# A change to a kernel

A Trainium2 kernel in raw Bass. Each change is traced through the code before it is run; then its result is given, and at the end why.

## The inputs

The reference program's inputs, by name, type and shape:

~~~text
x: float32 [32, 128, 128]
ctx_1024: float32 [32, 77, 128]
mask_BxSxS2_ik0: int32 [32, 128, 77]
mask_1x1xSxS2_ik0: int32 [1, 1, 128, 77]
L0_xattn_Wq: float32 [128, 1024]
L0_xattn_Wk: float32 [128, 1024]
L0_xattn_Wv: float32 [128, 1024]
L0_xattn_Wo: float32 [1024, 128]
L0_ffn_kernel: float32 [128, 128]
L0_ffn_bias: float32 [128]
L0_ffn_a: float32 [128, 16]
L0_ffn_b: float32 [16, 128]
L1_xattn_Wq_w: float32 [128, 128]
L1_xattn_Wq_b: float32 [128]
L1_xattn_Wk_w: float32 [128, 128]
L1_xattn_Wk_b: float32 [128]
L1_xattn_Wv_w: float32 [128, 128]
L1_xattn_Wv_b: float32 [128]
L1_xattn_Wo_w: float32 [128, 128]
L1_xattn_Wo_b: float32 [128]
L1_ffn_w_gate: float32 [512, 128]
L1_ffn_w_up: float32 [512, 128]
L1_ffn_w_down: float32 [128, 512]
~~~

## The kernel

This version passes the check below. Parts that the changes do not touch are left out, as marked.

~~~python
import math
from contextlib import ExitStack
import numpy as np
import concourse.bass as bass
from concourse import mybir
ALU = mybir.AluOpType
ACT = mybir.ActivationFunctionType
F32 = mybir.dt.float32
BF16 = mybir.dt.bfloat16
F32R = mybir.dt.float32r
I32 = mybir.dt.int32
AX = mybir.AxisListType.X
R_ADD = bass.bass_isa.ReduceOp.add
R_MAX = bass.bass_isa.ReduceOp.max
B, S, D, KL = 32, 128, 128, 77
# ... lines 16 to 23 left out
CROW = 96
# ... lines 25 to 29 left out
VT = 5
RING = 5
def constants():
# ... lines 33 to 51 left out
    rows = np.arange(128)
    blk = (rows[:, None] // DK1 % 8 == np.arange(8)[None, :]).astype(np.float32)
    half = (rows[:, None] // 64 == np.arange(2)[None, :]).astype(np.float32)
    eighth = ((rows[:, None] // RPAD == np.arange(8)[None, :]) & (rows[:, None] % RPAD < KR)).astype(np.float32)
    return {
        "c_rope": rope, "c_id": np.eye(128, dtype=np.float32), "c_idb": bits(np.eye(128)),
        "c_fold0": bits(fold0), "c_fold1": bits(fold1),
        "c_blocks": np.concatenate([blk, half, eighth], 1),
# ... lines 60 to 67 left out
class Steps:
    def __init__(self, engine, sem):
        self.engine, self.sem, self.n, self.base = engine, sem, 0, 0
# ... lines 71 to 78 left out
    def enter(self, i, first, per):
        self.before, self.per = self.n, per
        self.base, self.n = i * per + (self.before - first * per), 0
# ... lines 82 to 86 left out
    row = lambda name: t[name].rearrange("(a d) -> a d", a=1).broadcast_to([S, D])
# ... lines 88 to 105 left out
class FfnWeights:
    def __init__(self, nc, ctx, t):
# ... lines 108 to 111 left out
        self.row_max, self.turned, self.lora_sbuf, self.lora_done, self.ready = (
            ctx.enter_context(nc.semaphore("f0_" + n))
# ... lines 114 to 143 left out
class Layer1Start:
    def __init__(self, nc, ctx, t):
        sb = lambda name, shape, dt: ctx.enter_context(nc.sbuf_tensor("s1_" + name, shape, dt))
        sem = lambda name: ctx.enter_context(nc.semaphore("s1_" + name))
# ... lines 148 to 184 left out
    def rows(self, dve, steps, p):
# ... lines 186 to 193 left out
    def bias(self, pool, p, bias, ready):
        pool.wait_ge(*ready)
        pool.wait_ge(self.xhat_ready, p + 1)
        rows = self.t["x"][:, bass.ds(2 * p, 2), :]
        self.nc.gpsimd.tensor_tensor(rows, rows, bias[:].broadcast_to([S, 2, D]), ALU.add).then_inc(self.bias_added, 1)
class LastFfnFront:
    G = 4
    def __init__(self, nc, ctx, t):
        sb = lambda name, shape, dt: ctx.enter_context(nc.sbuf_tensor("f1_" + name, shape, dt))
        sem = lambda name: ctx.enter_context(nc.semaphore("f1_" + name))
# ... lines 204 to 311 left out
    def rows(self, pe, g, bank):
# ... lines 313 to 320 left out
def layer0_attention(nc, ctx, t):
    sb = lambda name, shape, dt: ctx.enter_context(nc.sbuf_tensor("a0_" + name, shape, dt))
    sem = lambda name: ctx.enter_context(nc.semaphore("a0_" + name))
# ... lines 324 to 371 left out
    bank = t["bank"]
# ... lines 373 to 381 left out
    a_full, a_free = [sem(f"a_full{i}") for i in range(2)], [sem(f"a_free{i}") for i in range(2)]
# ... lines 383 to 386 left out
    weights_split, keys_split, values_split, hi_ready = (sem(n) for n in ("weights_split", "keys_split", "values_split", "hi_ready"))
    dve_step, pool_step = sem("dve_step"), sem("pool_step")
    first_turned = sem("first_turned")
    t["first_free"], t["first_added"], t["first_scores"] = a_free, out_added, s_full
    X_CHUNKS = 8
    Q_GROUPS = 4
    VALUE_SLOT = {0: (1,), **{8 * o + 1: (VT * o + 2,) for o in range(B // 8)}, **{8 * o + 3: (VT * o + 3,) for o in range(B // 8)},
                  **{8 * o + 5: (VT * o + 4,) for o in range(B // 8)},
                  **{8 * o - 1: (VT * o, VT * o + 1) for o in range(1, B // 8)}}
    KEY_TASKS = [(0, 2 * h, 2 * h + 2, 2 * i, 2 * i + 2) for h in range(2) for i in range(4)]
    KEY_TASKS += [(q, 0, 4, i, i + 1) for q in range(1, B // 4) for i in range(TILES)]
    KEYS = {0: ((), (), range(4, 6), range(6, 8)), 1: (range(8, 9), range(9, 10), range(10, 12), range(12, 14)),
            2: (range(14, 16), (), (), ())}
# ... lines 400 to 407 stand in the diff
        return VALUE_SLOT.get(b, ())[:1]
    def later_values(b):
        return VALUE_SLOT.get(b, ())[1:]
    def pa_tasks():
        yield from ([("X", 0)] + [("Q", 0, k) for k in range(4)] + [("V", 0, 0)] + [("K", n) for n in range(4)]
                    + [("V", 0, 1), ("C",), ("X", 1), ("T", 0), ("S", 0)])
        for b in range(B):
            p = b // 2
            lead, second, middle, late = ([("K", n) for n in some] for some in keys_at(b))
            first_half, second_half = ([("V", u, half) for u in ahead_values(b)] for half in range(2))
            later_first, later_second = ([("V", u, half) for u in later_values(b)] for half in range(2))
# ... lines 419 to 434 stand in the diff
        TASK[name] = (i % 2, count[i % 2])
        count[i % 2] += 1
    t["first_tasks"] = count
    HI = {name: i + 1 for i, name in enumerate(name for name in TASK if name[0] in "XC")}
    MADE, WHOLE = (1,), (2, 3)
    def keys_roped(n):
        return n if n <= 2 else max(2, n - 2)
    def empty(engine, name):
        engine.wait_ge(a_free[TASK[name][0]], TASK[name][1])
        return pa[TASK[name][0]]
    def full(engine, name):
        engine.wait_ge(a_full[TASK[name][0]], TASK[name][1] + 1)
        return pa[TASK[name][0]]
    def read(engine, name):
        engine.wait_ge(a_free[TASK[name][0]], TASK[name][1] + 1)
# ... lines 450 to 458 left out
    def context_task(c, i):
        return next(name for name in TASK if name[0] in "XC" and (c, i) in contexts_of(name))
# ... lines 461 to 472 left out
        return min(128, 8 * KL - 128 * (u % VT))
    def pieces(u):
        r, end, out = 128 * (u % VT), 128 * (u % VT) + value_rows(u), []
        while r < end:
            stop = min(end, (r // KL + 1) * KL)
            out.append((8 * (u // VT) + r // KL, r % KL, r - 128 * (u % VT), stop - r))
            r = stop
        return out
    def placed(u):
        return 16 * sum(len(pieces(v)) for v in range(u % 4, u + 1, 4))
    def tiles_of(b):
        first = VT * (b // 8)
        return [u for u in range(first, first + VT) if any(piece[0] == b for piece in pieces(u))]
# ... lines 486 to 499 stand in the diff
    PV_GROUPS = ((0, 1), (2, 3), ())
    VW = DK0 + 1
    HALVES = (slice(0, S // 2), slice(S // 2, S))
    def slots(slot):
        for b in range(B):
            slot(b, b // 2, b // 2 % 2, b % 2, b < B - 2)
    def more_pre(p):
        return p + 2 < PAIRS
    def pair(p, n):
        return p == n
    def last_pair(p):
        return p == PAIRS - 1
    def x_chunk(i):
        rows = slice(B // X_CHUNKS * i, B // X_CHUNKS * (i + 1))
        return x[:, rows, :], t["x_dram"][rows].rearrange("b s d -> s b d")
    def sync(sp, second):
        def load_mask(p):
            sp.dma_start(mask_in[p % 2][:], t["mask0"][2 * p:2 * p + 2].rearrange("b s k -> s b k")).then_inc(masks_in[p % 2], 16)
        def load_context(c, parts=(0, 1)):
            rows = t["ctx"].rearrange("b k d -> (b k) d")
            if 0 in parts:
                sp.dma_start(ctx_in[c % 2][:, 0:2, :], rows[QK * c:QK * c + 256].rearrange("(i r) d -> r i d", r=128)).then_inc(
                    contexts_in[c % 2], 16)
            if 1 in parts:
                sp.dma_start(ctx_in[c % 2][0:QK - 256, 2, :], rows[QK * c + 256:QK * c + QK]).then_inc(
                    contexts_in[c % 2] if c > 0 else context_end_in, 16)
        def place_values(u):
            for half in range(2):
                read(sp, ("V", u, half))
# ... lines 529 to 568 left out
    def gpsimd(pool, second):
# ... lines 570 to 583 left out
        def rope_turn(p, P, k):
            if pair(p, 0) and k == 3:
# ... lines 586 to 590 left out
            made = pair(p, 0) and k == 3
# ... lines 592 to 595 left out
        def rope_keys(n):
            q, first, end, lo, hi = KEY_TASKS[n]
# ... lines 598 to 605 left out
            nc.gpsimd.tensor_tensor(kr[q % 2][:, lo:hi, first:end, :].rearrange("p i j s -> p i (j s)"), view(k_straight[n % 3]),
# ... lines 607 to 614 left out
        def slot(b, p, P, j, more):
            lead, second_keys, middle, late = keys_at(b)
            if j == 0:
                if more_pre(p):
                    pre(p + 2)
                for n in lead:
# ... lines 621 to 624 left out
                for n in middle:
# ... lines 626 to 628 left out
                for n in late[:1]:
# ... lines 630 to 632 left out
                for n in late[1:]:
                    rope_keys(n)
            else:
                for n in (*lead, *second_keys, *middle, *late):
                    rope_keys(n)
            if j == 1 and pair(p, PAIRS - 2):
                t["start"].deviation(pool, 0)
        slots(slot)
    def vector(dve, second):
        steps = Steps(dve, dve_step)
        def masks(p, P):
            dve.wait_ge(masks_in[P], 16 * (p // 2) + 16)
            if p > 1:
                full(dve, ("T", 2 * p - 3))
# ... lines 647 to 674 left out
        def split_turned(name):
            dve.wait_ge(hi_ready, HI[name])
            bank = pa[TASK[name][0]]
# ... lines 678 to 687 left out
            last.then_inc(a_free[TASK[name][0]], 1)
        def rope_queries(p, P, k):
# ... lines 690 to 694 left out
            nc.vector.stream_shuffle(turned[k % 3][:], pv,
                                     mask=[lane ^ 1 for lane in range(32)]).then_inc(a_free[TASK["Q", p, k][0]], 1)
        def rope_keys(n):
# ... lines 698 to 702 left out
            nc.vector.stream_shuffle(k_turned[n % 3], pv,
                                     mask=[lane ^ 1 for lane in range(32)]).then_inc(a_free[TASK["K", n][0]], 1)
        def turn_first(name, out, straight_out, temporary, pv, sine, cosine):
            bk = TASK[name][0]
            steps.did(nc.vector.tensor_tensor(straight_out, pv, cosine, ALU.mult))
            nc.vector.tensor_tensor(temporary, pv, sine, ALU.mult).then_inc(a_free[bk], 1)
# ... lines 709 to 724 left out
        def whole_keys(n):
# ... lines 726 to 737 left out
            nc.vector.tensor_tensor(out, view(bank[:, 0:QK]), view(turned_keys), ALU.subtract).then_inc(
                a_free[TASK[name][0]], 1)
        def maxima(b, P, j):
            for m in range(3):
                bk = SM_BANK[m]
                dve.wait_ge(s_full[bk], SM_COUNT[m](b) + 1)
                n, first = len(SM_HEADS[m]), CROW + SM_HEADS[m][0]
                if m < 2:
                    rows = am[P][:, j, first:first + 2 * n - 1:2]
                else:
                    rows = am[P][:, j, first:first + 4].rearrange("p (i e) -> p e i", e=2)
                nc.vector.tensor_reduce(rows, ps[bk][:, 0:n * KL].rearrange("p (h k) -> p h k", k=KL),
# ... lines 750 to 787 left out
        dve.wait_ge(keys_split, 1)
        nc.vector.tensor_tensor(wk_lo[:], wk[:], wk_hi[:].bitcast(F32), ALU.subtract).then_inc(keys_split, 1)
# ... lines 790 to 793 left out
        def slot(b, p, P, j, more):
            first = b == 0
            lead, second_keys, middle, late = keys_at(b)
            if j == 0 and last_pair(p):
                t["start"].rows(dve, steps, 0)
                t["ffn_weights"].quantise(dve, steps, pa[0])
                next(second)
# ... lines 801 to 803 left out
                next(second)
                normalise(b)
            elif j == 0:
                if more_pre(p):
                    statistics(p + 2)
                for n in lead:
                    rope_keys(n)
                rope_queries(p + 1, 1 - P, 0)
                if not first:
                    residual(b - 1)
                rope_queries(p + 1, 1 - P, 1)
                for n in middle:
                    rope_keys(n)
                rope_queries(p + 1, 1 - P, 2)
                maxima(b + 1, P, 1)
                for n in late[:1]:
                    rope_keys(n)
                rope_queries(p + 1, 1 - P, 3)
                for n in late[1:]:
                    rope_keys(n)
                normalise(b)
# ... lines 825 to 836 stand in the diff
                if more_pre(p) and lead:
                    split_turned(("X", p + 2))
                if more:
                    maxima(b + 1, 1 - P, 0)
                if more_pre(p) and not lead:
                    split_turned(("X", p + 2))
                for n in late:
                    rope_keys(n)
                normalise(b)
                if pair(p, PAIRS - 2):
                    t["start"].statistics(steps, 0)
                    t["ffn_weights"].row_maxima(dve)
                    t["start"].masks(dve, steps)
        slots(slot)
        next(second)
        residual(B - 1)
    def scalar(act, second):
# ... lines 854 to 873 left out
        def values_in(u, half):
            bank = full(act, ("V", u, half))
            if u > 1:
                act.wait_ge(values_in_place[(u - 2) % 4], placed(u - 2))
            n = value_rows(u)
            nc.scalar.copy(stage[u % 2].rearrange("p (h d) -> p h d", h=H0)[0:n, 8 * half:8 * half + 8, 0:DK0],
                           bank[0:n, :].rearrange("p (h d) -> p h d", d=DK0)).then_inc(a_free[TASK["V", u, half][0]], 1)
        def cast_queries(p, P, k):
            act.wait_ge(roped, Q_GROUPS * p + k + 1)
            nc.scalar.copy(qb[P][:, 2 * k:2 * k + 2], qr[P][:, 2 * k:2 * k + 2]).then_inc(queries_cast, 1)
        def cast_keys(b):
            act.wait_ge(k_roped, keys_roped(keys_of(b)))
            if b < 4:
                for n in WHOLE:
# ... lines 888 to 894 stand in the diff
            nc.scalar.copy(fold[:], ps[0][:].bitcast(BF16)[0:FOLD, 0:S]).then_inc(s_free[0], 1)
        def exps(b, gs):
            for g in gs:
                if g == 3 and b < B - 2:
                    nc.scalar.activation(probs[:, 12:16, :],
                                         full(act, ("S", b))[0:KL, :].rearrange("p (h s) -> p h s", s=S),
                                         ACT.Exp).then_inc(a_free[TASK["S", b][0]], 1)
                    continue
                act.wait_ge(s_full[ST_BANK[g]], ST_COUNT[g](b) + 1)
                nc.scalar.activation(probs[:, 4 * g:4 * g + 4, :],
                                     ps[ST_BANK[g]][0:KL, :].rearrange("p (h s) -> p h s", s=S),
                                     ACT.Exp).then_inc(s_free[ST_BANK[g]], 1)
        def turned_out(b, r):
            act.wait_ge(turned_full, 2 * b + r + 1)
            nc.scalar.copy(oTn[:, 4 * r:4 * r + 4, :],
                           po[r][:].rearrange("p (t s) -> p t s", s=S)).then_inc(turned_in, 1)
# ... lines 911 to 917 left out
        transposed(("X", 0))
        act.wait_ge(weights_in, WEIGHTS)
        nc.scalar.copy(wv_hi[:], wv[:]).then_inc(values_split, 1)
        values_in(0, 0)
        for k in range(Q_GROUPS):
            cast_queries(0, 0, k)
        values_in(0, 1)
        nc.scalar.copy(wk_hi[:], wk[:]).then_inc(keys_split, 1)
        cast_keys(0)
        transposed(("C",))
        transposed(("X", 1))
        fold_in(0)
        def slot(b, p, P, j, more):
# ... lines 931 to 940 stand in the diff
                exps(b, (0, 1))
                turned_out(b - 1, 0)
                turned_out(b - 1, 1)
                exps(b, (2, 3))
                next(second)
            else:
                exps(b, (3, 0, 1, 2))
                if j == 0:
# ... lines 949 to 974 stand in the diff
                        values_in(u, 0)
                    if more_pre(p):
                        transposed(("X", p + 2))
# ... lines 978 to 988 stand in the diff
    def tensor(pe, second):
        def transposes(name):
            if name[0] == "X":
                pe.wait_ge(xhat_ready, name[1] + 1)
            for c, i in contexts_of(name):
                if c == 0 and i == 2:
                    pe.wait_ge(context_end_in, 16)
                else:
                    pe.wait_ge(contexts_in[c % 2], 32 * (c // 2) + (32 if c % 2 else 16))
            bank, at = empty(pe, name), 0
            if name[0] == "X":
                at = 2 * S
                for j in range(2):
# ... lines 1002 to 1006 left out
            last.then_inc(a_full[TASK[name][0]], 1)
# ... lines 1008 to 1011 left out
        def project_queries(p, ks):
            for k in ks:
                if k == 0:
                    read(pe, ("X", p))
                bank = empty(pe, ("Q", p, k))
                for i in range(2):
                    cols = slice(256 * k + 128 * i, 256 * k + 128 * i + 128)
                    last = split_product(bank[:, 256 * i:256 * i + 256], wq_hi[:, cols], wq_lo[:, cols], xT_hi[:], xT_lo[:])
                last.then_inc(a_full[TASK["Q", p, k][0]], 1)
        def project_first_keys(n):
# ... lines 1022 to 1025 left out
            last.then_inc(a_full[TASK["K", n][0]], 1)
        def project_keys(n):
            q, first, end, lo, hi = KEY_TASKS[n]
            for i in range(3):
                if 128 * i < KL * end:
                    read(pe, context_task(q, i))
            bank, wide = empty(pe, ("K", n)), KL * (end - first)
            some = slice(q % 2 * QK + KL * first, q % 2 * QK + KL * end)
            for i in range(lo, hi):
                cols = slice(128 * i, 128 * i + 128)
                last = split_product(bank[:, wide * (i - lo):wide * (i - lo) + wide], wk_hi[:, cols], wk_lo[:, cols],
                                     ctxT_hi[:, some], ctxT_lo[:, some])
            last.then_inc(a_full[TASK["K", n][0]], 1)
        def project_values(u, half):
            first, n = 128 * (u % VT), value_rows(u)
            for q in range(2):
                for i in range(3):
                    if first < q * QK + 128 * i + rows_of(i) and q * QK + 128 * i < first + n:
                        read(pe, context_task(2 * (u // VT) + q, i))
            rows, cols = slice(first, first + n), slice(512 * half, 512 * half + 512)
            bank = empty(pe, ("V", u, half))
            split_product(bank[0:n, :], ctxT_hi[:, rows], ctxT_lo[:, rows], wv_hi[:, cols],
                          wv_lo[:, cols]).then_inc(a_full[TASK["V", u, half][0]], 1)
        def score_maxima(b, P, j):
            pe.wait_ge(masks_made, b // 2 + 1)
            for m in (2, 0, 1):
                bk, n = SM_BANK[m], len(SM_HEADS[m])
                pe.wait_ge(s_free[bk], SM_COUNT[m](b))
                nc.tensor.matmul(ps[bk][:, 0:n * KL].rearrange("p (h k) -> p h k", k=KL), t["identb"][:],
                                 am[P][:, j:j + 1, 0:KL].broadcast_to([S, n, KL]), start=True, stop=False,
                                 skip_group_check=True)
            pe.wait_ge(cast_done, b + 1)
            pe.wait_ge(queries_cast, Q_GROUPS * (b // 2 + 1))
            for m, i in SM_ORDER:
                h = SM_HEADS[m][i]
                e = 64 * (h % 2)
                if (m, i) == (2, 2):
                    pe.wait_ge(half_done, b + 1)
                last = nc.tensor.matmul(ps[SM_BANK[m]][:, i * KL:i * KL + KL], qb[P][e:e + 64, h // 2, j, :],
                                        kb[b % 2][e:e + 64, h // 2, :], start=False, stop=True, skip_group_check=True)
                if (m, i) == (2, 1):
                    last.then_inc(half_done, 1)
                if i == len(SM_HEADS[m]) - 1:
                    last.then_inc(s_full[SM_BANK[m]], 1)
        def turn_maxima(b, P, j):
# ... lines 1071 to 1077 stand in the diff
            nc.tensor.transpose(ps[0][:].bitcast(BF16)[0:FOLD, 0:S], am[P][:, j, :], t["identb"][:]).then_inc(s_full[0], 1)
        def scores(b, P, j, half):
            pair = (2 * half, 2 * half + 1)
            for g in pair:
                pe.wait_ge(s_free[ST_BANK[g]], ST_COUNT[g](b))
            for i in range(4):
                for g in pair:
                    h = ST_HEADS[g][i]
# ... lines 1086 to 1092 stand in the diff
                last.then_inc(s_full[ST_BANK[g]], 1)
        def all_scores(b, P, j):
            banks = [ps[0], ps[1], ps[2], None]
            for pair in ((2, 1), (0, 3)):
                for g in pair:
                    if g == 3:
                        banks[3] = empty(pe, ("S", b))
                    else:
                        pe.wait_ge(s_free[ST_BANK[g]], ST_COUNT[g](b))
                for i in range(4):
                    for g in pair:
                        h = ST_HEADS[g][i]
                        e = 64 * (h % 2)
                        nc.tensor.matmul(banks[g][0:KL, i * S:(i + 1) * S], kr[b // 4 % 2][e:e + 64, h // 2, b % 4, :],
                                         qr[P][e:e + 64, h // 2, j, :], start=i == 0, stop=False, skip_group_check=True)
        def all_folds(b):
            pe.wait_ge(a_free[TASK["T", b][0]], TASK["T", b][1] + 1)
            banks = (ps[0], ps[1], ps[2], pa[TASK["S", b][0]])
            for g in (3, 0, 1, 2):
# ... lines 1112 to 1114 left out
                last.then_inc(a_full[TASK["S", b][0]] if g == 3 else s_full[ST_BANK[g]], 1)
        def values(b, P, j, r):
# ... lines 1117 to 1119 left out
            for g in PV_GROUPS[r]:
                if g == 3 and b < B - 2:
                    read(pe, ("S", b))
                else:
                    pe.wait_ge(s_free[ST_BANK[g]], ST_COUNT[g](b) + 1)
            if r == 2 and not (isinstance(b, int) and b == 0):
                pe.wait_ge(out_added, b)
            for i, h in enumerate(PV_HEADS[r]):
                for rows in HALVES:
                    last = nc.tensor.matmul(po[r][rows, VW * i:VW * (i + 1)], probs[:, PROBS_SLOT[h], rows], vs[b % RING][:, h, :],
# ... lines 1130 to 1142 left out
        def out_projection(b):
            for i in range(TILES):
                if i % 4 == 0:
                    pe.wait_ge(turned_in, 2 * b + i // 4 + 1)
                last = nc.tensor.matmul(po[2][:, 0:D], oTn[:, i, :], wo[:, i, :], start=i == 0, stop=i == TILES - 1)
            last.then_inc(out_full, 1)
# ... lines 1149 to 1157 left out
        project_queries(0, (0, 1))
        idle_products(5)
        project_queries(0, (2,))
        idle_products(6)
        project_queries(0, (3,))
# ... lines 1163 to 1165 left out
        project_values(0, 0)
# ... lines 1167 to 1170 left out
        project_first_keys(2)
        idle_products(6)
        project_first_keys(3)
        idle_products(6)
        project_values(0, 1)
        idle_products(22)
        score_maxima(0, 0, 0)
        transposes(("C",))
        transposes(("X", 1))
        idle_products(6)
        all_scores(0, 0, 0)
        turn_maxima(0, 0, 0)
        def slot(b, p, P, j, more):
# ... lines 1184 to 1196 stand in the diff
                next(second)
                for r in range(3):
                    values(b, P, j, r)
            elif j == 0:
                all_folds(b)
                for n in lead:
                    project_keys(n)
                project_queries(p + 1, (0,))
# ... lines 1205 to 1222 stand in the diff
                for n in late[1:]:
                    project_keys(n)
                for r in range(3):
                    values(b, P, j, r)
                all_scores(b + 1, P, 1)
                turn_maxima(b + 1, P, 1)
# ... lines 1229 to 1236 stand in the diff
                for r in range(3):
                    values(b, P, j, r)
                next(second)
# ... lines 1240 to 1259 stand in the diff
                if more_pre(p):
                    transposes(("X", p + 2))
                score_maxima(b + 1, 1 - P, 0)
                for u in later_values(b):
                    project_values(u, 1)
                for n in late:
                    project_keys(n)
                for r in range(3):
# ... lines 1268 to 1273 stand in the diff
        next(second)
        out_projection(B - 1)
    return dict(sync=sync, gpsimd=gpsimd, vector=vector, scalar=scalar, tensor=tensor)
def layer1_attention(nc, ctx, t):
    sb = lambda name, shape, dt: ctx.enter_context(nc.sbuf_tensor("a1_" + name, shape, dt))
    sem = lambda name: ctx.enter_context(nc.semaphore("a1_" + name))
    x, bank = t["x"], t["bank"]
    wq, wk, wv, wo, bq, bk, bv, bo, fold_w, blocks = (
        t["a1"][n] for n in ("wq", "wk", "wv", "wo", "bq", "bk", "bv", "bo", "fold_w", "blocks"))
    start = t["start"]
    am, ampad, am_halves, kept_row, masks_ready = start.am, start.ampad, start.am_halves, start.kept_row, start.masks_ready
    spent = t["spent"]
    kept_all, xhat = part(spent["wq"], 0, [128, 2, S]), part(spent["wq"], 256, [S, 2, D])
# ... lines 1287 to 1329 left out
    def pairs_loop(engine, slot, steps=None, per=0):
# ... lines 1331 to 1333 left out
        with engine.Fori(2, PAIRS // 2 - 1) as i:
            if steps:
                steps.enter(i, 2, per)
            for half in range(2):
                for j in range(2):
                    slot(4 * i + 2 * half + j, 2 * i + half, half, j, True, i - 1, i - 2)
# ... lines 1340 to 1346 left out
    def pair(p, n):
# ... lines 1348 to 1364 left out
    def sync(sp, third):
# ... lines 1366 to 1375 left out
        yield
    def gpsimd(pool, third):
# ... lines 1378 to 1393 left out
        def out_bias(p):
            pool.wait_ge(setup, 3)
            pool.wait_ge(xhat_ready, p + 1)
            rows = x[:, bass.ds(2 * p, 2), :]
            nc.gpsimd.tensor_tensor(rows, rows, bo[:].broadcast_to([S, 2, D]), ALU.add).then_inc(bias_added, 1)
# ... lines 1399 to 1439 left out
        yield
    def vector(dve, third):
# ... lines 1442 to 1462 left out
        def queries(p, P):
# ... lines 1464 to 1483 left out
        def ffn_residual(p):
            dve.wait_ge(f_product, p + 1)
            dve.wait_ge(start.bias_added, p + 1)
            rows = x[:, bass.ds(2 * p, 2), :]
            nc.vector.tensor_tensor(rows, pm[:, 0:2 * D].rearrange("p (j d) -> p j d", d=D), rows, ALU.add).then_inc(f_done, 1)
# ... lines 1489 to 1493 left out
        yield
# ... lines 1495 to 1497 left out
        yield
        normalised_rows(0)
        start.rows(dve, steps, 1)
        yield
        ffn_residual(1)
        statistics(1)
        queries(0, 0)
        yield
        maxima(0)
        yield
        normalised_rows(1)
        def slot(b, p, P, j, more, g, prev):
            first = isinstance(b, int) and b == 0
            if not first:
# ... lines 1512 to 1526 left out
            if j == 0 and more_pre(p):
                start.rows(dve, steps, p + 2)
            if pair(p, 0):
                for n in (0, 1) if j == 0 else (2,):
                    front.weight_sum(dve, steps, n)
            if pair(p, 1) and j == 0:
                front.weight_steps(dve, steps, pm)
            if pair(p, PAIRS - 2):
                front.quantise_weight(steps, j)
            if pair(p, PAIRS - 1) and j == 0:
                front.quantise_weight(steps, 2)
            if pair(p, PAIRS - 1) and j == 1:
                front.weighted_steps(steps, 0, B - 2 * front.G)
            if not first:
# ... lines 1541 to 1550 left out
            if pair(p, PAIRS - 1) and j == 1:
                front.row_steps(steps, PAIRS // 2 - 2)
                front.gather(steps, PAIRS // 2 - 1, (0, 1, 2))
            if j == 0 and more:
                queries(p + 1, 1 - P)
# ... lines 1556 to 1559 left out
    def scalar(act, third):
# ... lines 1561 to 1574 left out
        def values_in(p):
            act.wait_ge(values_full, p + 1)
            act.wait_ge(vals_ready, 2 * p)
            nc.scalar.copy(vtmp[:].rearrange("p j m d -> p (j m d)"), pa[:]).then_inc(vals_in, 1)
        def cast_queries(p, P):
            act.wait_ge(q_ready, p + 1)
            nc.scalar.copy(q1b[P][:], q1[P][:])
# ... lines 1582 to 1587 left out
        def exps(b):
            for g in (2, 0, 1):
                act.wait_ge(s_full[g], b + 1)
                n = 4 if g < 2 else 2
                nc.scalar.activation(probs[:, 4 * g:4 * g + n, :], SCORES[g].rearrange("p (t s) -> p t s", s=S),
                                     ACT.Exp).then_inc(s_free[g], 1)
        def turned_out(b):
            act.wait_ge(o_full[1], 2 * b + 1)
            nc.scalar.copy(outT[:], TURNED).then_inc(o_free[1], 1)
# ... lines 1597 to 1603 left out
        yield
# ... lines 1605 to 1608 left out
        cast_queries(0, 0)
        cast_keys(0, 0, 0)
        yield
        values_in(0)
        cast_keys(0, 0, 1)
        def slot(b, p, P, j, more, g, prev):
            first = isinstance(b, int) and b == 0
# ... lines 1616 to 1620 left out
            if not first:
                turned_out(b - 1)
            exps(b)
            if j == 0:
                if more_pre(p):
                    ffn_turned(p + 2)
                if more:
                    keys_in(p + 1)
                    repeat_context(p + 1)
                    cast_queries(p + 1, 1 - P)
            if turn(P, j, prev, 1):
                front.round_rows(act, prev, (0, 1))
            if j == 1 and more:
                values_in(p + 1)
# ... lines 1635 to 1640 left out
            if pair(p, PAIRS - 1) and j == 0:
                front.copy_weight(act, 0, pm)
                front.copy_weight(act, 1, pa)
            if pair(p, PAIRS - 1) and j == 1:
# ... lines 1645 to 1649 left out
        turned_out(B - 1)
    def tensor(pe, third):
# ... lines 1652 to 1673 left out
        def score_maxima(b, p, P, j, first):
            pe.wait_ge(maxima_ready, b)
            if not first:
                out_projection(b - 2)
            pe.wait_ge(s_free[2], b)
            nc.tensor.matmul(pr[:, 0:256].rearrange("p (h k) -> p h k", k=RPAD), t["identb"][:],
                             ampad[:, KM:KP].rearrange("p (a k) -> p a k", a=1).broadcast_to([S, H1, RPAD]),
                             start=True, stop=False, skip_group_check=True)
            for rows, i, mask, to in MASK_TILES:
                nc.tensor.matmul(px[i][to, :].rearrange("p (h k) -> p h k", k=KM), t["identb"][rows, rows],
                                 mask[rows, 0:KM].rearrange("p (a k) -> p a k", a=1).broadcast_to([S // 2, 8, KM]),
                                 start=True, stop=False, skip_group_check=True)
            pe.wait_ge(cast_done[j], p + 1)
            lo, hi = FEATURES
            nc.tensor.matmul(pr[:, 0:128], q1b[P][lo, j, :], keysb[P][lo, j, 512:640],
                             start=False, stop=True, skip_group_check=True).then_inc(half_done, 1)
            nc.tensor.matmul(px[1][:], q1b[P][hi, j, :], keysb[P][hi, j, 0:512],
                             start=False, stop=True, skip_group_check=True).then_inc(x_full[1], 1)
            nc.tensor.matmul(px[0][:], q1b[P][lo, j, :], keysb[P][lo, j, 0:512],
                             start=False, stop=True, skip_group_check=True).then_inc(x_full[0], 1)
            pe.wait_ge(half_done, 2 * b + 1)
            nc.tensor.matmul(pr[:, 128:256], q1b[P][hi, j, :], keysb[P][hi, j, 512:640],
                             start=False, stop=True, skip_group_check=True).then_inc(x_full[2], 1)
# ... lines 1697 to 1700 left out
        def scores(b, P, j):
            for g in (2, 1, 0):
                pe.wait_ge(s_free[g], b)
            def score(g, i, half, tile, first):
                return nc.tensor.matmul(SCORES[g][:, i * S:(i + 1) * S], keys[P][FEATURES[half], j, 128 * tile:128 * tile + 128],
                                        q1[P][FEATURES[half], j, :], start=first, stop=False, skip_group_check=True)
            score(2, 0, 0, 4, True).then_inc(half_done, 1)
            for i in range(3):
                score(1, i, 1, i, i == 0)
                score(0, i, 0, i, i == 0)
            pe.wait_ge(half_done, 2 * b + 2)
            score(2, 1, 1, 4, False)
            score(0, 3, 0, 3, False)
            score(1, 3, 1, 3, False)
        def folds(b):
            pe.wait_ge(fold_ready, b + 1)
            for g in (2, 0, 1):
                tiles = range(4 * g, 4 * g + (4 if g < 2 else 2))
                for tile in tiles:
                    last = nc.tensor.matmul(SCORES[g][:, (tile % 4) * S:(tile % 4 + 1) * S], fold_w[:, tile, :], fold[:],
                                            start=False, stop=True, skip_group_check=True)
                last.then_inc(s_full[g], 1)
        def values(b, p, P, j):
# ... lines 1724 to 1728 left out
            for tile in range(8):
                if tile % 4 == 0:
                    pe.wait_ge(s_free[tile // 4], b + 1)
                for rows in HALVES:
                    nc.tensor.matmul(po[rows, 2 * N * tile:2 * N * (tile + 1)], probs[:, tile, rows],
# ... lines 1734 to 1736 left out
            for r in range(2):
                for rows in HALVES:
                    last = nc.tensor.matmul(po[rows, 8 * N * r:8 * N * (r + 1)], probs[:, 8 + r, rows],
# ... lines 1740 to 1746 left out
        def out_projection(b):
            pe.wait_ge(o_free[1], 2 * b + 1)
            nc.tensor.matmul(PROJECTED, outT[:], wo[:], start=True, stop=True).then_inc(o_full[1], 1)
# ... lines 1750 to 1766 left out
        yield
        pe.wait_ge(fold_set, 1)
        ffn_turn(0)
        yield
        pe.wait_ge(ffn_ready, 1)
        ffn_project(0)
        yield
        pe.wait_ge(first_free[0], t["first_tasks"][0])
        transposes(0, 0)
        ffn_turn(1)
        yield
        queries_keys(0)
        ffn_project(1)
        yield
        values_rows(0)
        yield
# ... lines 1783 to 1795 stand in the diff
                score_maxima(b + 1, p, P, 1, first)
            elif more:
                score_maxima(b + 1, p + 1, 1 - P, 0, False)
            else:
                out_projection(b - 1)
            if pair(p, 1) and j == 0:
                pe.wait_ge(front.means_read, 1)
            if j == 0 and more_pre(p):
                ffn_turn(p + 2)
            if j == 0 and more:
                queries_keys(p + 1)
            if j == 1 and more:
                values_rows(p + 1)
            if pair(p, PAIRS - 1) and j == 0:
# ... lines 1810 to 1812 left out
            if pair(p, PAIRS - 1) and j == 1:
                front.turn_weight(pe, 2, pa)
            values(b, p, P, j)
            if pair(p, 0) and j == 1:
                pe.wait_ge(f_done, 3)
                front.turn_sums(pe, pm)
            if back(P, j, prev):
                pe.wait_ge(f_done, p + 3 if more_pre(p) else PAIRS)
                front.rows(pe, prev, pm)
# ... lines 1822 to 1828 left out
        out_projection(B - 1)
    return dict(sync=sync, gpsimd=gpsimd, vector=vector, scalar=scalar, tensor=tensor)
def layer1_ffn(nc, ctx, t):
    sb = lambda name, shape, dt: ctx.enter_context(nc.sbuf_tensor("f1_" + name, shape, dt))
    sem = lambda name: ctx.enter_context(nc.semaphore("f1_" + name))
    x, bank = t["x"], t["bank"]
# ... lines 1835 to 1859 left out
    def sync(sp):
# ... lines 1861 to 1869 left out
        yield
    def gpsimd(pool):
# ... lines 1872 to 1879 left out
        def add_rows(u):
            pool.wait_ge(y_in, u + 1)
            rows = x[:, 2 * u:2 * u + 2, :]
            nc.gpsimd.tensor_tensor(rows, rows, y[u % 2][:], ALU.add).then_inc(x_done, 1)
# ... lines 1884 to 1902 left out
        yield
    def vector(dve):
# ... lines 1905 to 1931 left out
        yield
# ... lines 1933 to 1956 left out
    def scalar(act):
# ... lines 1958 to 1984 left out
        yield
# ... lines 1986 to 1999 left out
    def tensor(pe):
# ... lines 2001 to 2035 left out
        yield
        for u in range(UNITS):
# ... lines 2038 to 2042 left out
            if u in (2, 6):
                front.rows(pe, LAST - 1 + u // 6, pX)
# ... lines 2045 to 2050 left out
def build(nc, t):
    with ExitStack() as top:
# ... lines 2053 to 2066 left out
        first = layer0_attention(nc, top, t)
        t["front"] = LastFfnFront(nc, top, t)
        second, third = (stage(nc, top, t) for stage in (layer1_attention, layer1_ffn))
        def program(engine, name):
            last = third[name](engine)
            after = second[name](engine, last)
            first[name](engine, after)
# ... lines 2074 to 2100 left out
def kernel(**inputs):
    import concourse.bacc as bacc
    from concourse.bass_utils import run_bass_kernel_spmd
# ... lines 2104 to 2114 left out
~~~

## The check

Each version is built for the chip and then run in the instruction-level simulator with its race detector on. The run must end, and the outputs must be finite and agree with the reference within bounds. A version can fail by a data race, a semaphore race, a deadlock, NaN or inf, wrong values, a read of memory that it has not written, or a refusal by the build. The simulator fills memory that was never written with NaN and refuses most reads of bytes that still belong to an earlier tile.

## Change 1, to the kernel above

~~~diff
--- before.py
+++ after.py
@@ -400,8 +400,8 @@
     for q in range(1, B // 4 - 1):
         n = 8 + 8 * q
         KEYS[4 * q] = (range(n, n + 1), (), (), ())
-        KEYS[4 * q + 1] = (range(n + 1, n + 2), range(n + 2, n + 3), range(n + 3, n + 5), range(n + 5, n + 7))
-        KEYS[4 * q + 2] = (range(n + 7, n + 8), (), (), ())
+        KEYS[4 * q + 1] = (range(n + 1, n + 2), range(n + 2, n + 3), range(n + 3, n + 4), range(n + 4, n + 6))
+        KEYS[4 * q + 2] = (range(n + 6, n + 8), (), (), ())
     def keys_at(b):
         return KEYS.get(b, ((), (), (), ()))
     def ahead_values(b):
@@ -419,16 +419,15 @@
             if b % 2 == 0:
                 queries = [("Q", p + 1, k) for k in range(4)] if p + 1 < PAIRS else []
                 if b == 0:
-                    yield from (queries[:2] + first_half + middle[:1] + second_half + middle[1:] + queries[2:3] + late[:1]
-                                + queries[3:] + late[1:])
+                    yield from (queries[:2] + middle + queries[2:3] + first_half + second_half + late[:1] + queries[3:] + late[1:])
                 else:
                     yield from lead + queries
             else:
                 rows = [("X", p + 2)] if p + 2 < PAIRS else []
-                yield from (lead + second + middle[:1] + first_half + second_half + middle[1:] + later_first + rows
-                            + later_second + late)
+                yield from lead + first_half + second + second_half + middle + later_first + rows + later_second + late
+            if b + 1 < B - 1:
+                yield "T", b + 1
             if b + 1 < B - 2:
-                yield "T", b + 1
                 yield "S", b + 1
     TASK, count = {}, [0, 0]
     for i, name in enumerate(pa_tasks()):
@@ -486,14 +485,15 @@
     def keys_of(b):
         return 4 + 4 * (b // 2) if b < 4 else 8 + 8 * (b // 4)
     SM_BANK = (1, 2, 0)
-    FIRST_COUNT = lambda b: 2 * min(b, B - 2) + 4 * max(b - (B - 2), 0)
+    FIRST_COUNT = lambda b: 2 * b + max(b - (B - 2), 0)
     SM_COUNT = (lambda b: 2 * b, lambda b: 2 * b, FIRST_COUNT)
     SM_HEADS = ((0, 2, 4, 6, 8, 10), (1, 3, 5, 7, 9, 11), (12, 14, 13, 15))
     SM_ORDER = ((2, 0), (1, 0), (2, 1), (1, 1), (0, 0), (1, 2), (0, 1), (1, 3), (0, 2), (1, 4), (0, 3), (1, 5),
                 (0, 4), (2, 2), (0, 5), (2, 3))
     FOLD_COUNT = lambda b: FIRST_COUNT(b) + 1
     ST_BANK = (0, 1, 2, 0)
-    ST_COUNT = (lambda b: FIRST_COUNT(b) + (1 if b < B - 2 else 2), lambda b: 2 * b + 1, lambda b: 2 * b + 1, lambda b: FIRST_COUNT(b) + 3)
+    ST_COUNT = (lambda b: FIRST_COUNT(b) + (1 if b < B - 1 else 2), lambda b: 2 * b + 1, lambda b: 2 * b + 1,
+                lambda b: FIRST_COUNT(b) + (2 if b < B - 1 else 3))
     ST_HEADS = ((0, 2, 4, 6), (1, 3, 5, 7), (8, 10, 12, 14), (9, 11, 13, 15))
     PROBS_SLOT = {h: 4 * g + i for g in range(4) for i, h in enumerate(ST_HEADS[g])}
     PV_HEADS = (range(0, 6), range(6, 12), range(12, 16))
@@ -825,12 +825,12 @@
             else:
                 if last_pair(p):
                     next(second)
-                for n in (*lead, *second_keys):
+                for n in lead:
                     rope_keys(n)
                 if more_pre(p):
                     masks(p + 2, P)
                 residual(b - 1)
-                for n in middle:
+                for n in (*second_keys, *middle):
                     rope_keys(n)
                 if last_pair(p):
                     next(second)
@@ -888,7 +888,7 @@
                     read(act, ("K", n))
             nc.scalar.copy(kb[b % 2][:], kr[b // 4 % 2][:, :, b % 4, :]).then_inc(cast_done, 1)
         def fold_in(b):
-            if b < B - 2:
+            if b < B - 1:
                 nc.scalar.copy(fold[:], full(act, ("T", b))[:].bitcast(BF16)[0:FOLD, 0:S]).then_inc(a_free[TASK["T", b][0]], 1)
                 return
             act.wait_ge(s_full[0], FOLD_COUNT(b) + 1)
@@ -931,10 +931,7 @@
             lead, second_keys, middle, late = keys_at(b)
             if last_pair(p) and j == 0:
                 cast_keys(b + 1)
-                exps(b, (0,))
-                turned_out(b - 1, 0)
-                exps(b, (1, 2, 3))
-                turned_out(b - 1, 1)
+                exps(b, (0, 1, 2, 3))
                 next(second)
                 fold_in(b + 1)
             elif last_pair(p):
@@ -949,26 +946,25 @@
                     if more_pre(p):
                         normalised_rows(p + 2)
                     cast_keys(b + 1)
+                    cast_queries(p + 1, 1 - P, 0)
                     for u in ahead_values(b):
                         values_in(u, 0)
                         values_in(u, 1)
-                    cast_queries(p + 1, 1 - P, 0)
                     if b > 0:
                         cast_keys(b + 2)
                         cast_queries(p + 1, 1 - P, 1)
                 else:
                     for u in ahead_values(b):
-                        if not lead:
-                            values_in(u, 0)
+                        values_in(u, 0)
                         if later_values(b):
                             values_in(u, 1)
+                    if b == 1:
+                        cast_queries(p + 1, 1 - P, 1)
                     cast_queries(p + 1, 1 - P, 2)
                     cast_queries(p + 1, 1 - P, 3)
                     if b == 1:
                         cast_keys(b + 1)
                     for u in ahead_values(b):
-                        if lead:
-                            values_in(u, 0)
                         if not later_values(b):
                             values_in(u, 1)
                     for u in later_values(b):
@@ -978,11 +974,8 @@
                     for u in later_values(b):
                         values_in(u, 1)
                 fold_in(b + 1)
-                if b + 1 < B - 2:
-                    turned_out(b, 0)
-                    turned_out(b, 1)
-                if b == 0:
-                    cast_queries(p + 1, 1 - P, 1)
+                turned_out(b, 0)
+                turned_out(b, 1)
         slots(slot)
         turned_out(B - 1, 0)
         turned_out(B - 1, 1)
@@ -1071,7 +1064,7 @@
             pe.wait_ge(s_free[1], SM_COUNT[0](b) + 1)
             pe.wait_ge(s_free[2], SM_COUNT[1](b) + 1)
             pe.wait_ge(s_free[0], FOLD_COUNT(b))
-            if b < B - 2:
+            if b < B - 1:
                 nc.tensor.transpose(empty(pe, ("T", b))[:].bitcast(BF16)[0:FOLD, 0:S], am[P][:, j, :],
                                     t["identb"][:]).then_inc(a_full[TASK["T", b][0]], 1)
                 return
@@ -1086,7 +1079,10 @@
                     e = 64 * (h % 2)
                     nc.tensor.matmul(ps[ST_BANK[g]][0:KL, i * S:(i + 1) * S], kr[b // 4 % 2][e:e + 64, h // 2, b % 4, :],
                                      qr[P][e:e + 64, h // 2, j, :], start=i == 0, stop=False, skip_group_check=True)
-            for g in pair:
+        def folds(b, half):
+            if b < B - 1:
+                pe.wait_ge(a_free[TASK["T", b][0]], TASK["T", b][1] + 1)
+            for g in (2 * half, 2 * half + 1):
                 for i, h in enumerate(ST_HEADS[g]):
                     last = nc.tensor.matmul(ps[ST_BANK[g]][0:KL, i * S:(i + 1) * S], fold_w[:, h, :], fold[:],
                                             start=False, stop=True, skip_group_check=True)
@@ -1184,13 +1180,14 @@
             first = b == 0
             lead, second_keys, middle, late = keys_at(b)
             if j == 0 and last_pair(p):
-                scores(b, P, j, 0)
+                folds(b, 0)
                 pe.wait_ge(a_free[0], t["first_tasks"][0])
                 t["ffn_weights"].turn(pe, pa[0])
                 scores(b, P, j, 1)
+                folds(b, 1)
                 next(second)
+                out_projection(b - 1)
                 score_maxima(b + 1, P, 1)
-                out_projection(b - 1)
                 t["ffn_weights"].lora(pe, pa[0])
                 next(second)
                 turn_maxima(b + 1, P, 1)
@@ -1205,18 +1202,16 @@
                 if not first:
                     out_projection(b - 1)
                 project_queries(p + 1, (1,))
+                if first:
+                    pe.wait_ge(keys_split, 2)
+                for n in middle:
+                    project_keys(n)
+                project_queries(p + 1, (2,))
                 for u in ahead_values(b):
                     project_values(u, 0)
-                if first:
-                    pe.wait_ge(keys_split, 2)
-                for n in middle[:1]:
-                    project_keys(n)
+                score_maxima(b + 1, P, 1)
                 for u in ahead_values(b):
                     project_values(u, 1)
-                for n in middle[1:]:
-                    project_keys(n)
-                project_queries(p + 1, (2,))
-                score_maxima(b + 1, P, 1)
                 for n in late[:1]:
                     project_keys(n)
                 project_queries(p + 1, (3,))
@@ -1229,8 +1224,10 @@
                 turn_out(b)
             elif last_pair(p):
                 scores(b, P, j, 0)
+                folds(b, 0)
                 turn_out(b - 1)
                 scores(b, P, j, 1)
+                folds(b, 1)
                 next(second)
                 out_projection(b - 1)
                 next(second)
@@ -1240,20 +1237,19 @@
                 turn_out(b)
             else:
                 all_folds(b)
-                for n in (*lead, *second_keys):
+                for n in lead:
                     project_keys(n)
-                if not lead:
-                    for u in ahead_values(b):
-                        project_values(u, 0)
+                for u in ahead_values(b):
+                    project_values(u, 0)
+                    if not lead:
                         project_values(u, 1)
                 out_projection(b - 1)
-                for n in middle[:1]:
+                for n in second_keys:
                     project_keys(n)
                 if lead:
                     for u in ahead_values(b):
-                        project_values(u, 0)
                         project_values(u, 1)
-                for n in middle[1:]:
+                for n in middle:
                     project_keys(n)
                 for u in later_values(b):
                     project_values(u, 0)
@@ -1268,6 +1264,8 @@
                     values(b, P, j, r)
                 if b + 1 < B - 2:
                     all_scores(b + 1, 1 - P, 0)
+                else:
+                    scores(b + 1, 1 - P, 0, 0)
                 turn_maxima(b + 1, 1 - P, 0)
                 turn_out(b)
         slots(slot)
@@ -1783,13 +1781,14 @@
         pe.wait_ge(setup, 11)
         score_maxima(0, 0, 0, 0, True)
         yield
+        scores(0, 0, 0)
         turn_maxima(0)
         def slot(b, p, P, j, more, g, prev):
             first = isinstance(b, int) and b == 0
             if j == 0 and more:
                 transposes(p + 1, 1 - P)
-            scores(b, P, j)
             if not first:
+                scores(b, P, j)
                 turn_out(b - 1)
             folds(b)
             if j == 0:
~~~

### Trace

1. Hunks in order.
 - `KEYS[4q+1]`, `KEYS[4q+2]`: K task n+6 moves one slot later.
 - `pa_tasks`: order of K, Q and V in slot 0 and the odd slots; T now runs to 30, S still stops at 29. Touches `TASK`, `count`, `pa[0..1]`, `a_full`, `a_free`.
 - `FIRST_COUNT`, `ST_COUNT`: targets of `s_free[0]` and `s_full[0]` for b = 30, 31.
 - Vector, odd slots: second keys move after `residual`.
 - Scalar: `fold_in(30)` reads T; `turned_out(29)` moves from slot 30 to slot 29; the order of `values_in` and `cast_queries` changes.
 - Tensor: `turn_maxima(30)` writes a `pa` bank; `scores` loses its folds to a new `folds(b, half)`; slot orders change; `scores(30, .., 0)` runs in slot 29.
 - Layer 1 tensor: `scores(0, 0, 0)` goes ahead of `turn_maxima(0)`, and slot 0 skips it.

2. Key tasks. For q = 1, n = 16: slot 4 takes 16; slot 5 takes 17, 18, 19 and 20–21; slot 6 takes 22–23. Eight in all, none twice. `cast_keys(8)` in slot 6 wants `keys_of(8)` = 24, so K0–23, which slot 6's lead completes. K22 moves past no further X, since the next one is in slot 7. The context columns therefore survive as they did for K23.

3. Slot 0 banks. The prologue yields 15 names (0 to 14). Then Q0 is 15 (bank 1), Q1 16 (0), K4 17 (1), K5 18 (0), Q2 19 (1), V(1,0) 20 (0), V(1,1) 21 (1), K6 22 (0), Q3 23 (1), K7 24 (0), T1 25 (1), S1 26 (0). The tensor queue issues Q0, Q1, K4, K5, Q2, V(1,0), maxima, V(1,1), K6, Q3, K7, S1, T1. S1 and T1 swap but use different banks, so each bank's order agrees.
 Can it stall? V(1,0) needs K5 released, and vector does that before `maxima(1)`. `score_maxima(1)` needs `s_free[0] >= 2`, given by maxima(0) and exp g0, and `cast_done >= 2`, given after K roped 2. K6 needs V(1,0), copied by scalar after `cast_queries(1,0)`, which waits only on Q0. No cycle.

4. Odd slots. Slot 5: tasks are K17, V half 0, K18, V half 1, K19, X, K20, K21. Tensor issues exactly that. Vector takes K17, K18, K19, X, K20, K21; scalar takes V half 0, casts, V half 1. Slot 7 has no keys: V(5,0), V(5,1), V(6,0), X, V(6,1) in both lists. In slot 1, `cast_queries(1, .., 1)` now precedes casts 2 and 3, so `queries_cast` rises in group order to 8 before `score_maxima(2)` needs it.

5. Counts on bank 0. Through b = 29 each slot adds maxima and exp g0: 60. For b = 30: maxima 61, g0 62, g3 63. `FIRST_COUNT(30)` = 60, `ST_COUNT[0](30)` = 61, `ST_COUNT[3](30)` = 62. For b = 31: `FIRST_COUNT` = 62 + 1 = 63, maxima 64, fold copy 65, g0 66, g3 67; the targets are 65 for g0 and 66 for g3. All match, and `s_full[0]` rises by the same sequence.

6. Does `scores(30, .., 0)` in slot 29 land on unread maxima? It waits `s_free[0] >= 61` and `s_free[1] >= 61`, which are vector's `maxima(30)` on `SM_BANK` 0 and 1. T30 goes to `pa`, so `ps[0]` and `ps[1]` keep the partial sums until `folds(30, 0)`. That call waits `a_free[TASK["T", b][0]]`, after scalar filled `fold`. For b = 31 no such wait runs, but `scores(31, .., 0)` waits 65, the increment of the fold copy itself. Closed.

7. `turned_out(29)` in slot 29 waits `turned_full >= 59` and 60, made by `turn_out(29)` at the end of that tensor slot, after `turn_maxima(30)`. Scalar's `fold_in(30)` comes first and its T30 comes first too. `oTn` was last read by `out_projection(28)`, issued earlier on tensor; the Trainium skill's TensorE page says MATMULs start and complete in program order. `out_projection(29)` in slot 30 finds 59 and 60 present. Slot 31 still turns out 30. In slot 30, `pa[0]` reuse waits the full `first_tasks[0]`, which now counts T30 if it sits there.

8. Layer 1. The old tail was `score_maxima(0, 0, 0, 0, True)`, a yield, `turn_maxima(0)`, then `scores(0)`. Now `scores(0, 0, 0)` stands directly after the yield. Its gates are `for g in (2, 1, 0): pe.wait_ge(s_free[g], b)` with b = 0: satisfied from the start. The next wait, `half_done >= 2`, is met by tensor's own increments. So nothing in `scores(0)` waits for vector to read what `score_maxima(0)` just wrote.

9. Do the two share a bank? `score_maxima` writes `pr[:, 0:256]` after `pe.wait_ge(s_free[2], b)`. `s_free[2]` is raised by `exps`, which reads `SCORES[2]`. That wait makes maxima b hold off until scalar has read group 2 of b - 1, so `pr` and `SCORES[2]` appear to share a bank: 256 columns of maxima plus two tiles of 128 would fill 512. The definitions of `pr` and `SCORES` are left out, so this is an inference from the wait.

10. Ordering in a middle trip. In slot b, `score_maxima(b+1)` follows the group 2 exps. A `turn_maxima(b+1)` is expected in the omitted tail, by analogy with the prologue, and the next slot's `scores(b+1)` follows. The transpose of the row maxima needs vector to have finished reading `pr` and `px`; its body is left out. In the old prologue `turn_maxima(0)` gave that order to `scores(0)` as well. The moved call loses it while the other trips keep it.

11. Run it for b = 0. The last maxima product into `pr[:, 128:256]` increments `x_full[2]`. Vector may start reducing `pr` only then. Tensor meanwhile does layer 0's `out_projection(31)`, whose only waits are `turned_in` 63 and 64, then issues `score(2, 0, 0, 4, True)` into `SCORES[2]`. No semaphore from vector stands between. If columns overlap, the maxima are overwritten under the reader. If they are disjoint, a TensorE write and a VectorE read still meet in one bank; the Trainium skill's PSUM page says that raises a collision even at disjoint columns.

12. A second place: `out_projection(31)` writes `po[2]`, which vector's last `residual(B - 1)` reads. Whether a layer 1 score bank aliases it is hidden, so this remains a question. Operands of `scores(0)` are ready: `cast_done[j] >= 1` in `score_maxima` follows q and keys, provided the casts read the same tiles.

13. Layer 0's reorderings and counts close. The weak place is the ungated `scores(0, 0, 0)` beside vector's read of layer 1's first maxima. The wait on `s_free[2]` inside `score_maxima` points to a shared bank, so a data race or bank conflict is forecast; separate hidden banks would let the version pass.

Verdict before the run: it fails with a data race (chance of passing: 36 in 100).

### Result

The version failed with a data race.

~~~text
PsumBankConflict: PSUM bank conflict (core 0): PE WRITE(bank4) and the earlier PE WRITE(bank4) both use PSUM bank 4, partitions 0-31, and nothing orders them: the earlier instruction is PE instruction #4115 and engine PE is only synchronized with PE instructions through #4112. PSUM collision: two Tensor Engine matmuls from different row tiles (stationary operands at SBUF partitions 64 and 0, tiling mode 64x128) write the same PSUM bank quadrant (partitions 0-127 and 0-127) without ordering. The PE array runs different row tiles of one tiling mode concurrently; on trn2 this is NRT error 1004 (PSUM_COLLISION) at 4 or more fp32 columns per matmul and silently wrong sums at 1-2 columns.
Prior Instruction I-10708 :  PE Matmult wait:S[a1_half_done]>=1 out=[dt.float32@bank4_set+128:[[512, 128], [1, 128]]] in=[dt.bfloat16@a0_wk_set+131584:[[2048, 64], [1, 128]], dt.bfloat16@a0_k_turned_set+119552:[[1848, 64], [1, 128]]] start_tensor_calc=False stop_tensor_calc=True tile_size=(64, 128) tile_position=(64, 0)  update:S[a1_x_full2]++1
Current Instruction I-10722 :  PE Matmult wait:S[a1_s_free0]>=0 out=[dt.float32@bank4_set+256:[[512, 128], [1, 128]]] in=[dt.float32@a0_wq_set+512:[[1024, 64], [1, 128]], dt.float32@a0_turned_set+512:[[1536, 64], [1, 128]]] start_tensor_calc=True stop_tensor_calc=False tile_size=(64, 128) tile_position=(0, 0)  update:S[a1_half_done]++1
~~~

## Trying a fix

Steps 9 to 11 found the missing gate. The message shows a nearer partner: I-10708, maxima at `bank4_set+128` from row 64, against I-10722, group 2 at `+256` from row 0. `half_done` orders neither. Restoring `scores(0)` behind `turn_maxima(0)` and `transposes(1, 1)` restores both orders.

~~~diff
--- before.py
+++ after.py
@@ -1782,5 +1782,4 @@
         score_maxima(0, 0, 0, 0, True)
         yield
-        scores(0, 0, 0)
         turn_maxima(0)
         def slot(b, p, P, j, more, g, prev):
@@ -1788,6 +1787,6 @@
             if j == 0 and more:
                 transposes(p + 1, 1 - P)
+            scores(b, P, j)
             if not first:
-                scores(b, P, j)
                 turn_out(b - 1)
             folds(b)
~~~

Slot 0 again issues its scores where the passing kernel did, likely after vector has read the maxima and after any waits in `transposes`. All of the layer 0 change stays. The remaining risk is a later fault: the total of `s_full[0]` is now 67 instead of 68, and layer 1 receives that semaphore as `first_scores` in left-out lines. The run had already reached layer 1, which weighs for a pass. Chance of passing: 85 in 100.

The patched version passed the check.

The run confirms that the fault lay in the layer 1 hunk; the version was not run on a chip. The patch cures it by taking that whole hunk back, so the early `scores(0, 0, 0)` is given up, while the layer 0 change stays. "Restores both orders" rests on left-out bodies of `turn_maxima` and `transposes`, and no run tested either alone. No printed place shows the same slip.

## Why change 1 failed

The deciding rule is in the message and in the Trainium skill's PSUM page: different row tiles may not access one bank at once, and queue order does not suffice. Before the change, `turn_maxima(0)` and slot 0's `transposes(p + 1, 1 - P)` stood between the two products; likely the first waits, through vector's maxima, on `x_full[2]`. If the two ran at once on a chip, the run could end with the collision error 1004, which the message gives for 4 or more fp32 columns per matmul: these products have 128 each.

The trace in hindsight. The forecast was right, but the trace named another pair: tensor against vector's read of the maxima. Steps 8, 9 and 11 found the moved call and the shared bank, and the run confirms step 9's inference. No step considered two TensorE writes from different row tiles. The tensor and vector overlap is likely also present; no run shows it. In step 8, "`half_done >= 2`, is met by tensor's own increments" holds, but the first score precedes that wait. Step 10 rested on omitted lines. On step 12's `po[2]` doubt, the patched version keeps `out_projection(B - 1)` and puts `turn_maxima(0)` and `transposes(1, 1)` before the scores, so its pass does not settle whether the early call would have met that bank.

To carry over. When a matmul group is moved ahead of the step that waited for an earlier group, check whether both write one PSUM bank, in the same 32-partition quadrant, from different row tiles of one tiling mode: queue order on TensorE does not order those. A wait that rests on the earlier product's completion does, directly or through another engine.
